# Half-width split of the activation hi/lo step between the Scalar and Vector engines, with doubled semaphore counts

A Trainium2 kernel in raw Bass, reviewed for correctness before it was run.

## The reference

~~~python
import numpy as np
import jax
import jax.numpy as jnp
def _softmax(x, axis=-1):
    return jax.nn.softmax(x, axis=axis)
def _gelu(x):
    return jax.nn.gelu(x, approximate=True)
def _silu(x):
    return jax.nn.silu(x)
def _sigmoid(x):
    return jax.nn.sigmoid(x)
def _layernorm(x, axis=-1, eps=1e-05):
    m = jnp.mean(x, axis=axis, keepdims=True)
    v = jnp.var(x, axis=axis, keepdims=True)
    return (x - m) / jnp.sqrt(v + eps)
def _scatter_add(tgt, idx, src, axis=0):
    return tgt.at[idx].add(src)
def _segment_sum(src, seg, n):
    return jax.ops.segment_sum(src, seg, n)
kernel_name = 'mk_cond_resid_d2_seqx_r8_a81c6f'
def setup_inputs(seed: int=0):
    np.random.seed(seed)
    _w = jnp.asarray
    def _rec_inputs():
        import jax
        import jax.numpy as jnp
        _rk = jax.random.key(seed)
        x = 7.22e-05 + 1 * jax.random.normal(jax.random.fold_in(_rk, 1), (128, 32, 128), jnp.float32)
        _lenS = 32 - jax.random.randint(jax.random.fold_in(_rk, 7), (128,), 0, max(1, 32 // 4) + 1, jnp.int32)
        _lenS2 = 32 - jax.random.randint(jax.random.fold_in(_rk, 8), (128,), 0, max(1, 32 // 4) + 1, jnp.int32)
        cond_8 = -0.104238 + 1.01173 * jax.random.normal(jax.random.fold_in(_rk, 11), (128, 8), jnp.float32)
        return (x, cond_8)
    x, cond_8 = _rec_inputs()
    def _L0_cond_setup():
        import jax, jax.numpy as jnp
        import numpy as np
        TOP_K = 2
        NUM_MOE_LAYERS = 12
        def _gemma_mlp(x, gate_w, up_w, down_w):
            g = jnp.einsum('bsh,hi->bsi', x, gate_w)
            u = jnp.einsum('bsh,hi->bsi', x, up_w)
            return jnp.einsum('bsi,ih->bsh', jax.nn.gelu(g, approximate=True) * u, down_w)
        key = jax.random.key(seed)
        ks = jax.random.split(key, 8)
        B, S, H, I, E = (32, 32, 128, 512, 8)
        std = 0.02
        return {'x': jax.random.normal(ks[0], (B, S, H), jnp.float32), 'router_logits': jax.random.normal(ks[1], (B, E), jnp.float32), 'skill_gate': jax.random.normal(ks[2], (E, H, I), jnp.float32) * std, 'skill_up': jax.random.normal(ks[3], (E, H, I), jnp.float32) * std, 'skill_down': jax.random.normal(ks[4], (E, I, H), jnp.float32) * std, 'shared_gate': jax.random.normal(ks[5], (H, I), jnp.float32) * std, 'shared_up': jax.random.normal(ks[6], (H, I), jnp.float32) * std, 'shared_down': jax.random.normal(ks[7], (I, H), jnp.float32) * std}
    _L0_cond_all = _L0_cond_setup()
    _L0_cond_in = {k: v for k, v in _L0_cond_all.items() if k in ('skill_gate', 'skill_up', 'skill_down', 'shared_gate', 'shared_up', 'shared_down')}
    del _L0_cond_all
    def _L1_cond_setup():
        import jax, jax.numpy as jnp
        import numpy as np
        R = 16
        ALPHA = 32.0
        SCALING = ALPHA / R
        key = jax.random.key(seed)
        ks = jax.random.split(key, 6)
        B, T, C, O, E = (16, 1500, 128, 128, 8)
        x = jax.random.normal(ks[0], (B, T, C), dtype=jnp.float32)
        w = jax.random.uniform(ks[1], (B, E), dtype=jnp.float32)
        W_base = jax.random.normal(ks[2], (O, C), dtype=jnp.float32) * 0.02
        b_base = jax.random.normal(ks[3], (O,), dtype=jnp.float32) * 0.02
        As = jax.random.normal(ks[4], (E, R, C), dtype=jnp.float32) * 0.02
        Bs = jax.random.normal(ks[5], (E, O, R), dtype=jnp.float32) * 0.02
        return {'x': x, 'w': w, 'W_base': W_base, 'b_base': b_base, 'As': As, 'Bs': Bs}
    _L1_cond_all = _L1_cond_setup()
    _L1_cond_in = {k: v for k, v in _L1_cond_all.items() if k in ('W_base', 'b_base', 'As', 'Bs')}
    del _L1_cond_all
    return {'x': x, 'cond_8': cond_8, 'L0_cond_skill_gate': _L0_cond_in['skill_gate'], 'L0_cond_skill_up': _L0_cond_in['skill_up'], 'L0_cond_skill_down': _L0_cond_in['skill_down'], 'L0_cond_shared_gate': _L0_cond_in['shared_gate'], 'L0_cond_shared_up': _L0_cond_in['shared_up'], 'L0_cond_shared_down': _L0_cond_in['shared_down'], 'L1_cond_W_base': _L1_cond_in['W_base'], 'L1_cond_b_base': _L1_cond_in['b_base'], 'L1_cond_As': _L1_cond_in['As'], 'L1_cond_Bs': _L1_cond_in['Bs']}
def reference(x, cond_8, L0_cond_skill_gate, L0_cond_skill_up, L0_cond_skill_down, L0_cond_shared_gate, L0_cond_shared_up, L0_cond_shared_down, L1_cond_W_base, L1_cond_b_base, L1_cond_As, L1_cond_Bs):
    import jax
    import jax.numpy as jnp
    def _L0_cond_ref(x, router_logits, skill_gate, skill_up, skill_down, shared_gate, shared_up, shared_down):
        import jax, jax.numpy as jnp
        import numpy as np
        TOP_K = 2
        NUM_MOE_LAYERS = 12
        def _gemma_mlp(x, gate_w, up_w, down_w):
            g = jnp.einsum('bsh,hi->bsi', x, gate_w)
            u = jnp.einsum('bsh,hi->bsi', x, up_w)
            return jnp.einsum('bsi,ih->bsh', jax.nn.gelu(g, approximate=True) * u, down_w)
        B = x.shape[0]
        E = skill_gate.shape[0]
        rw = jax.nn.softmax(router_logits.astype(jnp.float32), axis=-1)
        w, sel = jax.lax.top_k(rw, TOP_K)
        w = w / w.sum(axis=-1, keepdims=True)
        w = w.astype(x.dtype)
        scale = 1.0 / NUM_MOE_LAYERS
        w = scale * w + (1.0 - scale) * jax.lax.stop_gradient(w)
        dense_w = jnp.zeros((B, E), x.dtype).at[jnp.arange(B)[:, None], sel].add(w)
        def step(acc, params):
            g, u, d, we = params
            return (acc + we[:, None, None] * _gemma_mlp(x, g, u, d), None)
        out, _ = jax.lax.scan(step, jnp.zeros_like(x), (skill_gate, skill_up, skill_down, dense_w.T))
        out = out + _gemma_mlp(x, shared_gate, shared_up, shared_down)
        return out
    def _L1_cond_ref(x, w, W_base, b_base, As, Bs):
        import jax, jax.numpy as jnp
        import numpy as np
        R = 16
        ALPHA = 32.0
        SCALING = ALPHA / R
        out = jnp.einsum('btc,oc->bto', x, W_base) + b_base
        h = jnp.einsum('btc,erc->bter', x, As)
        lora = jnp.einsum('bter,eor,be->bto', h, Bs, w)
        return out + lora * SCALING
    x = x + _L0_cond_ref(x, cond_8, L0_cond_skill_gate, L0_cond_skill_up, L0_cond_skill_down, L0_cond_shared_gate, L0_cond_shared_up, L0_cond_shared_down)
    x = x + _L1_cond_ref(x, cond_8, L1_cond_W_base, L1_cond_b_base, L1_cond_As, L1_cond_Bs)
    return x
_drawn_inputs = setup_inputs
def setup_inputs(seed=0):
    import zlib
    import numpy as np
    out = dict(_drawn_inputs(seed))
    spreads = {}
    factors = {'L0_cond_skill_gate': 6.34,
     'L0_cond_skill_up': 6.284,
     'L0_cond_skill_down': 6.271,
     'L0_cond_shared_gate': 4.733,
     'L0_cond_shared_up': 4.652,
     'L0_cond_shared_down': 4.648,
     'L1_cond_b_base': 9.89}
    for name, (base, spread) in spreads.items():
        noise = np.random.default_rng([zlib.crc32(name.encode()), seed]).standard_normal(out[name].shape)
        drawn = base * np.exp(spread * noise) if base else spread * noise
        out[name] = jnp.asarray(drawn.astype(out[name].dtype))
    for name, factor in factors.items():
        out[name] = (out[name] * factor).astype(out[name].dtype)
    return out
~~~

## The kernel before

This version passed the check below.

Parts that the change does not touch are left out, as marked.

~~~python
from contextlib import ExitStack
import numpy as np
import concourse.bass as bass
from concourse import mybir
P = 128
B, S, H, I = 128, 32, 128, 512
E, K = 8, 2
R, LORA_SCALE = 16, 2.0
NUM_MOE_LAYERS = 12
T = 16
N = T * S
TILES = B // T
FULL = K * B // T
HALF = E - 1
UNITS = HALF + FULL
SLOTS = T * FULL + T // 2 * HALF
NB = I // P
FIRST = 2
LAST = TILES - FIRST
ALL = TILES + UNITS
MIXED = 2 * HALF
LATE = FIRST + MIXED
GU = 2 * I
WC = GU + NB * H
X_EARLY = 4
NC = 3
CH = WC // NC
C_TRI, C_ONE, C_STEP, C_TRI8, C_B, C_TILE, C_OWN, C_IOTA, C_ID, C_END = np.cumsum(
    [0, P, P, B // (T // 2), E * E, 1, UNITS, UNITS, SLOTS, P]).tolist()
C_EARLY = C_IOTA + E
# ... lines 31 to 49 left out
def moe_lora_kernel(nc, xT, cond, condT, skill_w, shared_w, lora_w, bias, const, outT):
    f32, f32r = mybir.dt.float32, mybir.dt.float32r
    i32, u32 = mybir.dt.int32, mybir.dt.uint32
    ALU, ACT, AX = mybir.AluOpType, mybir.ActivationFunctionType, mybir.AxisListType
    ENG = mybir.EngineType
    ds = bass.ds
    with ExitStack() as ctx:
        def sb(name, shape, dt=f32):
            return ctx.enter_context(nc.sbuf_tensor(name, shape, dt))
        def bank(name):
            return ctx.enter_context(nc.psum_tensor(name, [P, N], f32))
        def sem(name):
            return ctx.enter_context(nc.semaphore(name))
# ... lines 63 to 72 left out
        g = [sb(f"g{i}", [P, N]) for i in range(2)]
        a_hi = [sb(f"a_hi{j}", [P, N], f32r) for j in range(NB)]
        a_lo = [sb(f"a_lo{j}", [P, N], f32r) for j in range(NB)]
        lora_raw = sb("lora_raw", [P, 3 * P])
        lora_hi = sb("lora_hi", [P, 3 * P], f32r)
# ... lines 78 to 114 left out
        at_half = sb("at_half", [P, E])
        apart = sb("apart", [P, E])
        moved = sb("moved", [P, E])
        place = sb("place", [P, E])
        place_k = sb("place_k", [P, K, E])
        pos = sb("pos", [P, K])
        own = sb("own", [1, UNITS, E])
        owner = sb("owner", [1, E])
        past = sb("past", [1, UNITS, 2 * E - 1])
        expert_f = sb("expert_f", [1, UNITS])
        at_slot = sb("at_slot", [P, K, SLOTS], f32r)
        w_slot = sb("w_slot", [P, SLOTS])
        expert_i = sb("expert_i", [1, 32], i32)
        slot_i = sb("slot_i", [1, SLOTS], i32)
        pos_i = sb("pos_i", [1, B, K], i32)
        G = [bank("G0"), bank("G1")]
        U = [bank("U0"), bank("U1")]
        D = [bank("D0"), bank("D1")]
        HB, OB = bank("HB"), bank("OB")
        cond_in, const_in, const_rest_in = sem("cond_in"), sem("const_in"), sem("const_rest_in")
        x0_in, shared_in = sem("x0_in"), [sem(f"shared{k}_in") for k in range(NC)]
        x_in = [sem(f"x{t}_in") for t in range(1, TILES)]
        lora_in, bias_in, cond_er_in = sem("lora_in"), sem("bias_in"), sem("cond_er_in")
        raw_in = [sem("raw0_in"), sem("raw1_in")]
        negmax_ready, exp_done = sem("negmax_ready"), sem("exp_done")
        chosen_ready, counts_done = sem("chosen_ready"), sem("counts_done")
        rep_ready = sem("rep_ready")
        expert_ready, slots_ready = sem("expert_ready"), sem("slots_ready")
        tables_done, tables_ready = sem("tables_done"), sem("tables_ready")
        sh_hi_done, sh_lo_done = sem("sh_hi_done"), [sem(f"sh_lo{k}_done") for k in range(NC)]
        x_hi_done, x0_lo_done, x_lo_done = sem("x_hi_done"), sem("x0_lo_done"), sem("x_lo_done")
        lora_ready, lora_hi_done, lora_split = sem("lora_ready"), sem("lora_hi_done"), sem("lora_split")
        whi_done, gate_up_lo_done = sem("whi_done"), sem("gate_up_lo_done")
        full_down_lo_done, half_down_lo_done = sem("full_down_lo_done"), sem("half_down_lo_done")
        full_gathered, half_gathered = sem("full_gathered"), sem("half_gathered")
        gate_done, up_done, down_done = sem("gate_done"), sem("up_done"), sem("down_done")
        gelu_done, mul_done = sem("gelu_done"), sem("mul_done")
        ahi_done, alo_done = sem("ahi_done"), sem("alo_done")
        y_done = sem("y_done")
        pair_done, pairs_added = sem("pair_done"), sem("pairs_added")
        zhi_done, zlo_done = sem("zhi_done"), sem("zlo_done")
        h_done, hw_done = sem("h_done"), sem("hw_done")
        hhi_done, hlo_done = sem("hhi_done"), sem("hlo_done")
        o_done, out_ready = sem("o_done"), sem("out_ready")
        stored = [sem("stored0"), sem("stored1")]
        dve_step = sem("dve_step")
        block = ctx.enter_context(nc.Block())
        LORA_ORDER = [*range(FIRST, TILES - 1), 0, 1, TILES - 1]
        TAIL = {
            5: ((xg[0][:, 0, :], xg[0][:, 1, :]), G, (a_hi[2][:], a_lo[2][:])),
            6: ((xg[1][:, 0, :], xg[1][:, 1, :]), U, (a_hi[3][:], a_lo[3][:])),
            7: ((z_hi[1][:], z_lo[1][:]), (D[1], D[0]), (a_hi[0][:], a_lo[0][:])),
        }
        def cols(t, n=N):
            return ds(t * n, n)
        def rows(kind):
            return T // 2 if kind == "h" else T
        def steps_of(kind):
            return NB // 2 if kind == "h" else NB
        def first_step(v, kind):
            if kind == "h":
                return 3 * (v - FIRST) + NB * FIRST
            if kind == "m":
                return 3 * (v - FIRST - 1) + NB * FIRST + NB // 2
            if isinstance(v, int) and v < FIRST:
                return NB * v
            return NB * (v - LATE) + NB * FIRST + 3 * MIXED
        def number(v, kind):
            if kind == "f":
                return v - LATE + HALF + 1
            return half(v - FIRST) + 1
        def splits(kind):
            if kind == "h":
                return [(0, 1, 0), (1, 1, 1)]
            if kind == "m":
                return [(0, 0, 2), (1, 1, 0), (2, 1, 1), (3, 1, 2)]
            return [(0, 1, 0), (1, 1, 1), (2, 1, 2)]
        def first_slot(v, kind):
            if kind == "h":
                return (v - FIRST) * (T // 4) + FULL * T
            if kind == "m":
                return (v - FIRST - 1) * (T // 2)
            return (v - LATE + HALF) * T
        def half(r):
            return r // 2 if isinstance(r, int) else r >> 1
        @block.sync
        def _(sp):
            sp.dma_start(logits[:], cond).then_inc(cond_in, 16)
            def load_shared(k):
                c = slice(k * CH, (k + 1) * CH)
                sp.dma_start(w_raw[1][:, c], shared_w[:, c]).then_inc(shared_in[k], 16)
            sp.dma_start(const_sb[:, 0:C_EARLY], const[:, 0:C_EARLY]).then_inc(const_in, 16)
            load_shared(0)
            sp.dma_start(acc[:, 0:N], xT[:, 0:N]).then_inc(x0_in, 16)
            load_shared(1)
# ... lines 210 to 214 left out
                e = sp.value_load(expert_i[0:1, ds(v - FIRST, 1)], min_val=0, max_val=E - 1)
                if before == "h":
                    sp.wait_ge(half_down_lo_done, number(v - 2, before))
                elif before is not None:
                    sp.wait_ge(full_down_lo_done, number(v - 2, before))
                sp.dma_start(w_raw[par][:], skill_w[ds(e, 1)].rearrange("e p c -> p (e c)")
                             ).then_inc(raw_in[par], 16)
            sp.wait_ge(expert_ready, 1)
            fetch(2, 0)
            sp.wait_ge(sh_hi_done, NC)
            for k in range(NC):
                sp.wait_ge(sh_lo_done[k], 1)
            fetch(3, 1)
            sp.dma_start(lora_raw[:], lora_w).then_inc(lora_in, 16)
            sp.dma_start(bias_sb[:], bias).then_inc(bias_in, 16)
            for r in range(R):
                sp.dma_start(cond_er[r:P:R, :], condT).then_inc(cond_er_in, 16)
            with sp.Fori(4, 15, 2) as v:
                fetch(v, 0, "h")
                fetch(v + 1, 1, "m")
            fetch(16, 0, "h")
            fetch(17, 1, "m")
            with sp.Fori(18, 23, 2) as v:
                fetch(v, 0, "f")
                fetch(v + 1, 1, "f")
            fetch(24, 0, "f")
            for n, t in enumerate(LORA_ORDER):
                sp.wait_ge(out_ready, n + 1)
                sp.dma_start(outT[:, t * N:(t + 1) * N], out_sb[n % 2]).then_inc(stored[n % 2], 16)
            sp.wait_ge(stored[0], 16 * (TILES // 2))
            sp.wait_ge(stored[1], 16 * (TILES // 2))
        @block.tensor
        def _(pe):
            def product(out, lhs, rhs, start, stop):
                pe.matmul(out, lhs[0], rhs[0], start=start, stop=False)
                pe.matmul(out, lhs[0], rhs[1], start=False, stop=False)
                return pe.matmul(out, lhs[1], rhs[0], start=False, stop=stop)
            def down(v, par, kind, ring, j, w):
                if j == 0:
                    if not (isinstance(v, int) and v < 2):
                        pe.wait_ge(y_done, v - 1)
                    if kind != "s":
                        pe.wait_ge(half_down_lo_done if kind == "h" else full_down_lo_done, number(v, kind))
                    elif isinstance(v, int) and v == 0:
                        pe.wait_ge(sh_lo_done[2], 1)
                    elif isinstance(v, int) and v == 1:
                        pe.wait_ge(tables_ready, 1)
                pe.wait_ge(alo_done, first_step(v, kind) + j + 1)
                blocks, n = NB // steps_of(kind), rows(kind) * S
                for i in range(blocks):
                    b = blocks * j + i
                    c = slice(GU + b * H, GU + (b + 1) * H)
                    a = (ring + j) % NB
                    last = product(D[par][:, 0:n], (w[0][:, c], w[1][:, c]),
                                   (a_hi[a][:, i * n:(i + 1) * n], a_lo[a][:, i * n:(i + 1) * n]),
                                   start=b == 0, stop=b == NB - 1)
                if b == NB - 1:
                    last.then_inc(down_done, 1)
            def unit(v, par, this, before, ring, t=None, buf=None, after_step=()):
                w = (sh_hi, sh_lo) if this == "s" else (w_hi[par], w_lo[par])
                w_before = (sh_hi, sh_lo) if before == "s" else (w_hi[1 - par], w_lo[1 - par])
                blocks, n = NB // steps_of(this), rows(this) * S
                if this != "s":
                    r = v - FIRST
                    x = xg_half if this == "h" else xg[buf]
                    rhs = (x[:, 0, :], x[:, 1, :])
                    pe.wait_ge(half_gathered if this == "h" else full_gathered, number(v, this))
                else:
                    rhs = tuple(x_hl[:, ds(t * T, T), k, :] for k in range(2))
                for j in range(steps_of(this)):
                    q = first_step(v, this) + j
                    first = isinstance(v, int) and q < 2
                    if blocks * j % 2 == 0 and this != "s":
                        pe.wait_ge(gate_up_lo_done, 2 * r + 1 + blocks * j // 2)
                    if j % 2 == 0 and isinstance(v, int) and v == 0:
                        pe.wait_ge(sh_lo_done[j // 2], 1)
                    if not first:
                        pe.wait_ge(gelu_done, q - 1)
                    for i in range(blocks):
                        c = 2 * (blocks * j + i) * P
                        last = product(G[j % 2][:, i * n:(i + 1) * n], (w[0][:, c:c + P], w[1][:, c:c + P]),
                                       rhs, True, True)
                    last.then_inc(gate_done, 1)
                    if not first:
                        pe.wait_ge(alo_done, q - 1)
                    for i in range(blocks):
                        c = 2 * (blocks * j + i) * P + P
                        last = product(U[j % 2][:, i * n:(i + 1) * n], (w[0][:, c:c + P], w[1][:, c:c + P]),
                                       rhs, True, True)
                    last.then_inc(up_done, 1)
                    if j >= 2:
                        down(v, par, this, ring, j - 2, w)
                    elif before is not None:
                        k = steps_of(before)
                        down(v - 1, 1 - par, before, (ring - k) % NB, k - 2 + j, w_before)
                    for k, f, args in after_step:
                        if k == j:
                            f(*args)
            lora = [(lora_hi[:, k * P:(k + 1) * P], lora_lo[:, k * P:(k + 1) * P]) for k in range(3)]
            def lora_in_products(n, z, banks, reused=False):
                pe.wait_ge(zlo_done, n + 1)
                if reused:
                    pe.wait_ge(hlo_done, n)
                    pe.wait_ge(out_ready, n)
                product(banks[0][:], lora[0], z, True, True).then_inc(h_done, 1)
                product(banks[1][:], lora[1], z, True, False)
            def lora_out_product(n, h, banks):
                pe.wait_ge(hlo_done, n + 1)
                product(banks[1][:], lora[2], h, False, True).then_inc(o_done, 1)
            pe.wait_ge(const_in, 16)
            pe.wait_ge(chosen_ready, 1)
            pe.matmul(HB[:, 0:E], const_sb[:, C_TRI:C_ONE], chosen[:], start=True, stop=True)
            pe.matmul(HB[:, E:2 * E], const_sb[:, C_ONE:C_STEP], chosen[:], start=True, stop=True
                      ).then_inc(counts_done, 1)
            def table_products():
                pe.wait_ge(slots_ready, 1)
                pe.wait_ge(rep_ready, 2)
                for k in range(K):
                    for part in range(2):
                        pe.matmul(OB[:, 0:SLOTS], w_rep[:, part, k, :], at_slot[:, k, :],
                                  start=k + part == 0, stop=k + part == K)
                for k in range(K):
                    pe.matmul(HB[:, 0:SLOTS], b_rep[:], at_slot[:, k, :], start=k == 0, stop=k == K - 1)
                for k in range(K):
                    last = pe.matmul(D[1][:, k * B:(k + 1) * B], pos_rep[:, k, :], ident[:],
                                     start=True, stop=True)
                last.then_inc(tables_done, 1)
            pe.wait_ge(x_hi_done, 1)
            pe.wait_ge(x0_lo_done, 1)
            unit(0, 0, "s", None, 0, t=0, after_step=[(1, table_products, ())])
            pe.wait_ge(x_hi_done, 2)
            pe.wait_ge(x_lo_done, 1)
# ... lines 347 to 374 left out
            down(30, 0, "s", 2, 2, (sh_hi, sh_lo))
            pe.wait_ge(gelu_done, first_step(ALL, "s"))
            lora_in_products(5, *TAIL[5][0:2])
            down(30, 0, "s", 2, 3, (sh_hi, sh_lo))
            lora_in_products(6, *TAIL[6][0:2])
            lora_out_product(4, (h_hi[:], h_lo[:]), (HB, OB))
            lora_in_products(7, *TAIL[7][0:2])
            lora_out_product(5, TAIL[5][2], TAIL[5][1])
            lora_out_product(6, TAIL[6][2], TAIL[6][1])
            lora_out_product(7, TAIL[7][2], TAIL[7][1])
        @block.scalar
        def _(act):
            act.wait_ge(negmax_ready, 1)
            act.activation(expd[:], logits[:], ACT.Exp, bias=negmax[:, 1:2], scale=1.0,
                           accum_out=expsum[:, 0:1]).then_inc(exp_done, 1)
            act.activation(gelu_unused[:], negmax[:, 1:2], ACT.Gelu_apprx_tanh)
            def split_x(t):
                act.wait_ge(x0_in if t == 0 else x_in[t - 1], 16)
                act.activation(x_hl[:, t * T:(t + 1) * T, 0, :],
                               acc[:, t * N:(t + 1) * N].rearrange("p (b s) -> p b s", s=S), ACT.Copy
                               ).then_inc(x_hi_done, 1)
            for k in range(NC):
                act.wait_ge(shared_in[k], 16)
                c = slice(k * CH, (k + 1) * CH)
                act.activation(sh_hi[:, c], w_raw[1][:, c], ACT.Copy).then_inc(sh_hi_done, 1)
                if k == 0:
                    split_x(0)
            for t in range(1, X_EARLY):
                split_x(t)
            def split_weights(v, par, k):
                if k == 0:
                    act.wait_ge(raw_in[par], 16 * half(v - FIRST) + 16)
                c = slice(k * CH, (k + 1) * CH)
                act.activation(w_hi[par][:, c], w_raw[par][:, c], ACT.Copy).then_inc(whi_done, 1)
            def unit(v, par, this="s", ring=2, nxt=False, between=(), after_step=()):
                for j in range(steps_of(this)):
                    q = first_step(v, this) + j
                    first = isinstance(v, int) and q < 2
                    act.wait_ge(gate_done, q + 1)
                    if not first:
                        act.wait_ge(mul_done, q - 1)
                    act.activation(g[j % 2][:], G[j % 2][:], ACT.Gelu_apprx_tanh).then_inc(gelu_done, 1)
                    for k, on, chunk in splits(this) if nxt else ():
                        if k == j:
                            split_weights(v + on, (par + on) % 2, chunk)
                    for k, f, args in between:
                        if k == j:
                            f(*args)
                    act.wait_ge(mul_done, q + 1)
                    act.activation(a_hi[(ring + j) % NB][:], U[j % 2][:], ACT.Copy).then_inc(ahi_done, 1)
                    for k, f, args in after_step:
                        if k == j:
                            f(*args)
            def split_z(n, t, out, reused=False):
                if isinstance(t, int) and t < FIRST:
                    act.wait_ge(pairs_added, LAST + t)
                else:
                    act.wait_ge(y_done, t + UNITS + 1)
                if reused:
                    act.wait_ge(o_done, n - 1)
                act.activation(out, acc[:, cols(t)], ACT.Copy).then_inc(zhi_done, 1)
            def split_h(n, out, h_bank, reused=False):
                act.wait_ge(hw_done, n + 1)
                if reused:
                    act.wait_ge(o_done, n)
                act.activation(out, h_bank[:], ACT.Copy).then_inc(hhi_done, 1)
            def output(n, par, o_bank, reused=True):
                act.wait_ge(o_done, n + 1)
                if reused:
                    act.wait_ge(stored[par], 16 * half(n))
                act.activation(out_sb[par], o_bank[:], ACT.Identity, bias=bias_sb[:, 0:1], scale=1.0
                               ).then_inc(out_ready, 1)
            def lora_steps(v, par):
                n = v - 26
                between = []
                if n > 0:
                    between = [(0, split_h, (n - 1, h_hi[:], HB, n > 1)),
                               (2, output, (n - 1, 1 - par, OB, n > 2))]
                return dict(between=between,
                            after_step=[(1, split_z, (n, v - 24, z_hi[par][:], n > 1))])
            def tables():
                act.wait_ge(tables_done, 1)
                act.activation(slot_i[:], HB[0:1, 0:SLOTS], ACT.Copy, scale=float(2 * S))
                act.activation(pos_i[:].rearrange("p b k -> p k b"),
                               D[1][0:1, 0:K * B].rearrange("p (k b) -> p k b", k=K), ACT.Copy,
                               scale=float(S)).then_inc(tables_ready, 1)
            unit(0, 0, ring=0, between=[((t - X_EARLY) // 2, split_x, (t,)) for t in range(X_EARLY, TILES)] + [(2, tables, ())])
            unit(1, 1, ring=0, nxt=True)
            unit(2, 0, "h", ring=0, nxt=True)
            with act.Fori(3, 12, 4) as v:
                unit(v, 1, "m", ring=2, nxt=True)
                unit(v + 1, 0, "h", ring=2, nxt=True)
                unit(v + 2, 1, "m", ring=0, nxt=True)
                unit(v + 3, 0, "h", ring=0, nxt=True)
            unit(15, 1, "m", nxt=True)
            with act.Fori(16, 23, 2) as v:
                unit(v, 0, "f", nxt=True)
                unit(v + 1, 1, "f", nxt=True)
            unit(24, 0, "f")
            def split_lora():
                act.wait_ge(lora_ready, 1)
                act.activation(lora_hi[:], lora_raw[:], ACT.Copy).then_inc(lora_hi_done, 1)
            unit(25, 1, between=[(0, split_lora, ())])
            act.wait_ge(bias_in, 16)
# ... lines 479 to 492 left out
        def _(dve):
# ... lines 494 to 525 left out
            def split_shared(k):
                dve.wait_ge(sh_hi_done, k + 1)
                c = slice(k * CH, (k + 1) * CH)
                dve.tensor_tensor(sh_lo[:, c], w_raw[1][:, c], sh_hi[:, c].bitcast(f32), ALU.subtract
                                  ).then_inc(sh_lo_done[k], 1)
            split_shared(0)
            dve.wait_ge(x_hi_done, 1)
            dve.tensor_tensor(x_hl[:, 0:T, 1, :], acc[:, 0:N].rearrange("p (b s) -> p b s", s=S),
                              x_hl[:, 0:T, 0, :].bitcast(f32), ALU.subtract).then_inc(x0_lo_done, 1)
            rank, length = HB[:, 0:E], HB[:, E:2 * E]
            tri = const_sb[:, C_TRI8:C_B].rearrange("p (e f) -> p e f", f=E)
# ... lines 537 to 547 left out
            seen(counted)
            left = step(dve.tensor_tensor(odd[:], counts[:, :, 0], counts[:, :, 1], ALU.subtract))
            ranked = step(dve.scalar_tensor_tensor(rest[:], counts[:, :, 1], -float(T), rank, ALU.mult, ALU.add))
            seen(left)
            masked = step(dve.tensor_tensor(before[:, 0], tri, odd[:].unsqueeze(1).to_broadcast([P, E, E]), ALU.mult))
            seen(spread)
            dve.tensor_tensor(w_rep[:, 1], w_all, w_rep[:, 0].bitcast(f32), ALU.subtract).then_inc(rep_ready, 1)
            seen(masked)
            ordered = step(dve.reduce_sum(odd_before[:], before[:, 0], AX.X))
# ... lines 557 to 559 left out
            seen(halved)
            filled = step(dve.tensor_tensor(fulls[:], counts[:, :, 0], halves[:], ALU.subtract))
            inside = step(dve.scalar_tensor_tensor(in_half[:], rest[:], 0.0, halves[:], ALU.is_ge, ALU.mult))
            seen(filled)
            masked = step(dve.tensor_tensor(before[:, 1], tri, fulls[:].unsqueeze(1).to_broadcast([P, E, E]), ALU.mult))
            seen(masked)
            seen(step(dve.reduce_sum(start[:], before[:, 1], AX.X)))
            near = step(dve.scalar_tensor_tensor(at_full[:], start[:], float(T), rank, ALU.mult, ALU.add))
            seen(near)
            seen(step(dve.scalar_tensor_tensor(apart[:], at_half[:], float(SLOTS - T // 2), at_full[:], ALU.add, ALU.subtract)))
            seen(step(dve.tensor_tensor(moved[:], in_half[:], apart[:], ALU.mult)))
            seen(step(dve.tensor_tensor(place[:], at_full[:], moved[:], ALU.add)))
            seen(step(dve.tensor_tensor(place_k[:], hot[:], place[:].unsqueeze(1).to_broadcast([P, K, E]), ALU.mult)))
            placed = step(dve.reduce_sum(pos[:], place_k[:], AX.X))
            seen(placed)
            dve.wait_ge(const_rest_in, 16)
            for k in range(K):
                dve.tensor_scalar(at_slot[:, k, :], const_sb[:, C_IOTA:C_ID], pos[:, k:k + 1], None, ALU.is_equal)
            dve.tensor_copy(pos_rep[:], pos[:].unsqueeze(2).to_broadcast([P, K, P])).then_inc(slots_ready, 1)
            def experts():
                tables = (1, UNITS, E)
                owned = step(dve.tensor_tensor(
                    own[:], const_sb[0:1, C_OWN:C_IOTA].unsqueeze(2).to_broadcast(tables),
                    odd_before[0:1, :].unsqueeze(1).to_broadcast(tables), ALU.is_equal))
                named = step(dve.scalar_tensor_tensor(
                    owner[:], const_sb[0:1, C_IOTA:C_IOTA + E], float(1 - E), halves[0:1, :], ALU.add, ALU.mult))
                dve.tensor_tensor(
                    past[:, :, 0:E - 1], const_sb[0:1, C_TILE:C_OWN].unsqueeze(2).to_broadcast([1, UNITS, E - 1]),
                    start[0:1, 1:E].unsqueeze(1).to_broadcast([1, UNITS, E - 1]), ALU.is_ge)
                seen(named)
                seen(step(dve.tensor_tensor(
                    past[:, :, E - 1:], own[:], owner[:].unsqueeze(1).to_broadcast(tables), ALU.mult)))
                seen(step(dve.reduce_sum(expert_f[:], past[:], AX.X)))
                dve.tensor_copy(expert_i[:, 0:UNITS], expert_f[:]).then_inc(expert_ready, 1)
            def slot_weights():
                dve.wait_ge(tables_done, 1)
                return step(dve.tensor_copy(w_slot[:], OB[:, 0:SLOTS]))
            def split_weights(v, par, k):
                dve.wait_ge(whi_done, NC * (v - FIRST) + k + 1)
                c = slice(k * CH, (k + 1) * CH)
                dve.tensor_tensor(w_lo[par][:, c], w_raw[par][:, c], w_hi[par][:, c].bitcast(f32),
                                  ALU.subtract).then_inc(full_down_lo_done if k == 2 else gate_up_lo_done, 1)
            def unit(v, par, this="s", ring=2, between=(), after_step=()):
                for j in range(steps_of(this)):
                    q = first_step(v, this) + j
                    dve.wait_ge(gelu_done, q + 1)
                    dve.wait_ge(up_done, q + 1)
                    dve.tensor_tensor(U[j % 2][:], g[j % 2][:], U[j % 2][:], ALU.mult).then_inc(mul_done, 1)
                    for k, f, args in between:
                        if k == j:
                            f(*args)
                    dve.wait_ge(ahi_done, q + 1)
                    a = (ring + j) % NB
                    dve.tensor_tensor(a_lo[a][:], U[j % 2][:], a_hi[a][:].bitcast(f32), ALU.subtract
                                      ).then_inc(alo_done, 1)
                    for k, f, args in after_step:
                        if k == j:
                            f(*args)
            def finish_routed(v, par, kind):
                m, slot = rows(kind), first_slot(v, kind)
                dve.wait_ge(down_done, v + 1)
                dve.tensor_tensor(y[:, ds(slot * S, m * S)].rearrange("p (b s) -> p b s", s=S),
                                  D[par][:, 0:m * S].rearrange("p (b s) -> p b s", s=S),
                                  w_slot[:, ds(slot, m)].unsqueeze(2).to_broadcast([P, m, S]),
                                  ALU.mult).then_inc(y_done, 1)
            def finish_shared(v, par, t):
                dve.wait_ge(down_done, v + 1)
                if not (isinstance(v, int) and v < FIRST):
                    dve.wait_ge(pairs_added, TILES if t == TILES - 1 else t - FIRST + 1)
                dve.tensor_tensor(acc[:, cols(t)], D[par][:], acc[:, cols(t)], ALU.add).then_inc(y_done, 1)
            def split_z(n, t, out, z_high):
                dve.wait_ge(zhi_done, n + 1)
                dve.tensor_tensor(out, acc[:, cols(t)], z_high.bitcast(f32), ALU.subtract
                                  ).then_inc(zlo_done, 1)
            def weigh_h(n, t, h_bank):
                dve.wait_ge(h_done, n + 1)
                dve.tensor_tensor(h_bank[:].rearrange("p (b s) -> p b s", s=S),
                                  h_bank[:].rearrange("p (b s) -> p b s", s=S),
                                  cond_er[:, ds(t * T, T)].unsqueeze(2).to_broadcast([P, T, S]),
                                  ALU.mult).then_inc(hw_done, 1)
            def split_h(n, out, h_high, h_bank):
                dve.wait_ge(hhi_done, n + 1)
                dve.tensor_tensor(out, h_bank[:], h_high.bitcast(f32), ALU.subtract).then_inc(hlo_done, 1)
            def split_steps(v, par, this, nxt):
                return [(k, split_weights, (v + on, (par + on) % 2, chunk))
                        for k, on, chunk in splits(this) if not (nxt == "h" and on == 1 and chunk == 2)]
            def mixed(v, ring, nxt="h"):
                if nxt == "h" and isinstance(v, int) and v == 3:
                    two_before = (finish_shared, (1, 1, 1))
                else:
                    two_before = (finish_routed, (v - 2, 1, "m"))
                unit(v, 1, "m", ring, [(0, *two_before)] + split_steps(v, 1, "m", nxt) +
                     [(3, finish_routed, (v - 1, 0, "h"))])
            def half_unit(v, ring):
                unit(v, 0, "h", ring, split_steps(v, 0, "h", "m"))
            def full(v, par, before="f"):
                unit(v, par, "f", 2, split_steps(v, par, "f", "f") + [(3, finish_routed, (v - 1, 1 - par, before))])
            unit(0, 0, ring=0, between=[(0, experts, ()), (1, split_shared, (2,))])
            weighed = slot_weights()
            unit(1, 1, ring=0, between=split_steps(1, 1, "s", "h") + [(3, finish_shared, (0, 0, 0))])
            half_unit(2, 0)
            seen(weighed)
# ... lines 662 to 685 left out
            def split_lora():
                dve.wait_ge(lora_hi_done, 1)
                dve.tensor_tensor(lora_lo[:], lora_raw[:], lora_hi[:].bitcast(f32), ALU.subtract
                                  ).then_inc(lora_split, 1)
            unit(25, 1, between=[(1, finish_routed, (24, 0, "f")), (2, split_lora, ())])
# ... lines 691 to 715 left out
        def _(pool):
# ... lines 717 to 719 left out
            pool.tensor_tensor(sh_lo[:, CH:2 * CH], w_raw[1][:, CH:2 * CH], sh_hi[:, CH:2 * CH].bitcast(f32),
                               ALU.subtract).then_inc(sh_lo_done[1], 1)
            pool.wait_ge(const_rest_in, 16)
            pool.tensor_copy(ident[:], const_sb[:, C_ID:C_END]).then_inc(rep_ready, 1)
            for t in range(1, TILES):
                pool.wait_ge(x_hi_done, t + 1)
                pool.tensor_tensor(x_hl[:, t * T:(t + 1) * T, 1, :],
                                   acc[:, t * N:(t + 1) * N].rearrange("p (b s) -> p b s", s=S),
                                   x_hl[:, t * T:(t + 1) * T, 0, :].bitcast(f32), ALU.subtract
                                   ).then_inc(x_lo_done, 1)
            pool.wait_ge(tables_ready, 1)
            pool.wait_ge(x0_lo_done, 1)
            pool.wait_ge(x_lo_done, TILES - 1)
            def gather(v, kind, buf=None, after=None, its="m"):
                if after is not None:
                    its = "h" if kind == "h" else its
                    pool.wait_ge(up_done, first_step(after, its) + steps_of(its))
                _, row = nc.values_load_multi_w_load_instructions(
                    slot_i[0:1, ds(first_slot(v, kind), rows(kind))], engines=[ENG.Pool],
                    min_val=0, max_val=(B - 1) * 2 * S,
                    skip_runtime_bounds_check_because="the slots hold 64 times a batch row's number")
                flat = x_hl[:].rearrange("p b k s -> p (b k s)")
                x = xg_half if kind == "h" else xg[buf]
                for i in range(rows(kind)):
                    last = pool.tensor_copy(x[:, :, i * S:(i + 1) * S],
                                            flat[:, ds(row[i], 2 * S)].rearrange("p (k s) -> p k s", s=S))
                last.then_inc(half_gathered if kind == "h" else full_gathered, 1)
            def split_down(v):
                c = slice(2 * CH, 3 * CH)
                pool.wait_ge(whi_done, NC * (v - FIRST) + NC)
                pool.wait_ge(gate_up_lo_done, 2 * (v - FIRST) + 2)
                pool.tensor_tensor(w_lo[0][:, c], w_raw[0][:, c], w_hi[0][:, c].bitcast(f32),
                                   ALU.subtract).then_inc(half_down_lo_done, 1)
            gather(2, "h")
            gather(3, "m", 0)
# ... lines 755 to 797 left out
_OUT = "out_dram"
def kernel(**inputs):
# ... lines 800 to 803 left out
    def packed(gate, up, down):
        lead = gate.shape[:-2]
        gate = gate.reshape(*lead, H, NB, 1, P)
        up = up.reshape(*lead, H, NB, 1, P)
        both = np.concatenate([gate, up], axis=-2).reshape(*lead, H, GU)
        down = np.moveaxis(down.reshape(*lead, NB, P, H), -3, -2).reshape(*lead, P, NB * H)
        return np.ascontiguousarray(np.concatenate([both, down], axis=-1))
    a = {n: np.asarray(v) for n, v in inputs.items()}
# ... lines 812 to 825 left out
    aps = {n: nc.dram_tensor(n, v.shape, mybir.dt.from_np(v.dtype), kind="ExternalInput").ap()
           for n, v in arrays.items()}
    outT = nc.dram_tensor(_OUT, (H, B * S), mybir.dt.float32, kind="ExternalOutput").ap()
# ... lines 829 to 832 left out
~~~

## The change

Each step turns the product left in `U[j % 2]` into a rounded high part `a_hi` on the Scalar engine and a remainder `a_lo` on the Vector engine. The change cuts both operations into two 256-column halves, so that the Vector engine can subtract the first half while the Scalar engine copies the second. `ahi_done` and `alo_done` now rise twice per step, and the waits in the Vector and Tensor engines are rescaled to match. The aim is to shorten the serial chain from multiply to down-projection.

~~~diff
--- before.py
+++ after.py
@@ -158,8 +158,9 @@
         o_done, out_ready = sem("o_done"), sem("out_ready")
         stored = [sem("stored0"), sem("stored1")]
         dve_step = sem("dve_step")
         block = ctx.enter_context(nc.Block())
+        HALVES = [slice(0, N // 2), slice(N // 2, N)]
         LORA_ORDER = [*range(FIRST, TILES - 1), 0, 1, TILES - 1]
         TAIL = {
             5: ((xg[0][:, 0, :], xg[0][:, 1, :]), G, (a_hi[2][:], a_lo[2][:])),
             6: ((xg[1][:, 0, :], xg[1][:, 1, :]), U, (a_hi[3][:], a_lo[3][:])),
@@ -258,9 +259,9 @@
                     elif isinstance(v, int) and v == 0:
                         pe.wait_ge(sh_lo_done[2], 1)
                     elif isinstance(v, int) and v == 1:
                         pe.wait_ge(tables_ready, 1)
-                pe.wait_ge(alo_done, first_step(v, kind) + j + 1)
+                pe.wait_ge(alo_done, 2 * (first_step(v, kind) + j + 1))
                 blocks, n = NB // steps_of(kind), rows(kind) * S
                 for i in range(blocks):
                     b = blocks * j + i
                     c = slice(GU + b * H, GU + (b + 1) * H)
@@ -295,9 +296,9 @@
                         last = product(G[j % 2][:, i * n:(i + 1) * n], (w[0][:, c:c + P], w[1][:, c:c + P]),
                                        rhs, True, True)
                     last.then_inc(gate_done, 1)
                     if not first:
-                        pe.wait_ge(alo_done, q - 1)
+                        pe.wait_ge(alo_done, 2 * (q - 1))
                     for i in range(blocks):
                         c = 2 * (blocks * j + i) * P + P
                         last = product(U[j % 2][:, i * n:(i + 1) * n], (w[0][:, c:c + P], w[1][:, c:c + P]),
                                        rhs, True, True)
@@ -420,9 +421,11 @@
                     for k, f, args in between:
                         if k == j:
                             f(*args)
                     act.wait_ge(mul_done, q + 1)
-                    act.activation(a_hi[(ring + j) % NB][:], U[j % 2][:], ACT.Copy).then_inc(ahi_done, 1)
+                    for c in HALVES:
+                        act.activation(a_hi[(ring + j) % NB][:, c], U[j % 2][:, c], ACT.Copy
+                                       ).then_inc(ahi_done, 1)
                     for k, f, args in after_step:
                         if k == j:
                             f(*args)
             def split_z(n, t, out, reused=False):
@@ -607,12 +610,13 @@
                     dve.tensor_tensor(U[j % 2][:], g[j % 2][:], U[j % 2][:], ALU.mult).then_inc(mul_done, 1)
                     for k, f, args in between:
                         if k == j:
                             f(*args)
-                    dve.wait_ge(ahi_done, q + 1)
                     a = (ring + j) % NB
-                    dve.tensor_tensor(a_lo[a][:], U[j % 2][:], a_hi[a][:].bitcast(f32), ALU.subtract
-                                      ).then_inc(alo_done, 1)
+                    for i, c in enumerate(HALVES):
+                        dve.wait_ge(ahi_done, 2 * q + 1 + i)
+                        dve.tensor_tensor(a_lo[a][:, c], U[j % 2][:, c], a_hi[a][:, c].bitcast(f32),
+                                          ALU.subtract).then_inc(alo_done, 1)
                     for k, f, args in after_step:
                         if k == j:
                             f(*args)
             def finish_routed(v, par, kind):
~~~

## The check

The check is the build for the chip, then a run in the instruction-level simulator with its race detector on. The run must end, and the outputs must be finite and agree with the reference within bounds. The ways it can end:

A. it passes
B. a data race: two accesses to the same memory (SBUF, PSUM or DRAM) that nothing orders, a PSUM bank conflict among them
C. a semaphore race: a wait that different increments can meet, or an increment or clear that is not ordered with a wait and can change what the wait sees
D. deadlock or hang: instructions wait on each other for ever, whether the build finds the cycle, the simulator stops, or the run times out
E. NaN or inf turns up in an output or on the way
F. wrong values: finite, but they differ from the reference by more than the check allows
G. a read of memory that was never written or still holds another tile's data, or an access out of bounds
H. the build refuses the kernel: no space, an operand or instruction that the hardware rules do not allow, or a check of the builder such as low-precision accumulation
I. the chip stops the program with an error

## The review, before the run

**Counts.** `ahi_done` rises by 2 per step. Before half i the Vector engine waits `2 * q + 1 + i`, which is 2q+1 and then 2q+2. Only the Scalar engine raises it, in order, so each value names exactly one half.

`alo_done` also rises by 2 per step. `down` needs steps 0..q complete and waits `2 * (first_step(v, kind) + j + 1)`, which is correct. The up product needs the previous user of `U[j % 2]`, step q-2, to be finished. It waits `2 * (q - 1)`, which is also correct.

There are 8 + 42 + 60 = 110 steps, so the final count is 220. `cond_er_in` already reaches 256 in the version that passed, so the range is safe. Loop-variable expressions are only multiplied and added, as `first_step` already does. The elided parts show no changed lines; an unscaled wait left there is a small risk.

**Deadlock.** The Scalar engine issues both halves back to back with no wait between them. The Vector engine therefore always gets its second increment, and no new cycle appears.

**SBUF reuse.** The Scalar engine writes `a_hi[..][:, 256:512]` while the Vector engine reads `a_hi[..][:, 0:256]`. These bytes are disjoint. Ring slot q-4 is free because `mul_done` for q follows `up_done` for q, and the Tensor engine issued `down` for q-4 before that up product. The tail's use of `a_hi[0]`, `a_hi[2]` and `a_hi[3]` still follows the last `down` calls through `h_done`.

**Shapes and values.** N is 512 and the halves are 256 columns. For the "h" kind each half is one block (n = 256); for the other kinds it is half of one block. The two halves cover every column, the dtypes are unchanged, and the arithmetic is identical per element. Nothing unwritten is read.

**PSUM, the place that deserves the least trust.** `U[0]` and `U[1]` are each one `[P, N]` fp32 tensor: 512 × 4 bytes = 2 KiB, exactly one bank on all four quadrants. Both halves of `U[j % 2]` therefore share a bank.

Before the change, every access to that bank was serial:
- the Tensor engine wrote it;
- the Vector multiply followed, after `up_done`;
- the Scalar copy followed, after `mul_done`;
- the Vector subtract followed, after `ahi_done` for the whole copy;
- the next Tensor write followed, after `alo_done`.

Now the Scalar engine issues its second copy, reading `U[j % 2][:, 256:512]`, right after the first. The first copy's increment releases `dve.wait_ge(ahi_done, 2 * q + 1)`, and the Vector engine then reads `U[j % 2][:, 0:256]`. No semaphore orders that subtract against the second copy.

The overlap is real in time. By the skill's cost formulas the Scalar half takes about (172 + 256) / 1.2 ≈ 357 ns and the Vector half about (120 + 256) / 0.96 ≈ 392 ns. In unit 0, steps 0 and 1 put `experts` and `split_shared` in front of the subtract. Steps 2 and 3 have nothing there, so the two reads run together.

The columns are disjoint and both accesses are reads, so no value is endangered in the ordinary sense. The Trainium skill's page on PSUM says that is not enough. Two different engines on one bank and quadrant collide even when both only read and their columns are disjoint, and the readers mostly get wrong data. The rule is to guard by bank, not by address.

The rest of the visible kernel follows that rule. `tables` reads `HB` and `D[1]` while `slot_weights` reads `OB`, and `HB` passes between engines through `hw_done`, `hhi_done` and `hlo_done`.

The remaining doubt is whether the race detector counts read against read in one bank. If it tracks only overlapping bytes or needs a write, everything else checks out and the kernel passes. A repair would make the first subtract wait for `2 * q + 2`, or place the halves in different banks.

Chances: A 25, B 67, C 2, D 2, E 0.5, F 1.5, G 0.5, H 1, I 0.5.

Forecast: B

## The result

The version failed with a data race.

~~~text
PsumBankConflict: PSUM bank conflict (core 0): DVE READ(U0) and the earlier Activation READ(U0) both use PSUM bank 2, partitions 0-31, and nothing orders them: the earlier instruction is Activation instruction #14 and engine DVE is only synchronized with Activation instructions through #13. Two engines may not access one 2048-byte PSUM bank within the same 32-partition quadrant at the same time, reads included and whether or not their bytes overlap (here partitions 0-127 on Activation and 0-127 on DVE): the bank is one single-ported RAM per partition and the hardware does not arbitrate. On trn2 the NEFF runs to completion and NRT reports TRAINIUM_NC_ERROR_TYPE_PSUM_COLLISION (NRT_EXEC_COMPLETED_WITH_ERR, code 1004), a colliding read can return corrupted data and a colliding Activation or DVE write is mostly dropped; measured for every pairing of a PE write, an Activation read or write and a DVE read or write in one block, clean across quadrants and across banks. Order the two with a semaphore wait, or put them on different banks. (neuron-cc's scheduler fences such pairs, in a pass concourse does not run; Tile serializes the accesses to each PSUM bank.)
Prior Instruction I-1511 : ACT Activation out=[dt.float32r@a_hi0_set+256:[[512, 128], [1, 256]]] in=[dt.float32@U0_set+256:[[512, 128], [1, 256]], 0, 1, 0] func=ActivationFunctionType.Copy  update:S[ahi_done]++1
Current Instruction I-2207 : DVE TensorTensor wait:S[ahi_done]>=1 out=[dt.float32r@a_lo0_set:[[512, 128], [1, 256]]] in=[dt.float32@U0_set:[[512, 128], [1, 256]], dt.float32@a_hi0_set:[[512, 128], [1, 256]]] op=AluOpType.subtract  update:S[alo_done]++1
~~~

## The repair

A later version passed the same check. Against the failing version:

~~~diff
--- before.py
+++ after.py
@@ -291,19 +291,19 @@
                         pe.wait_ge(sh_lo_done[j // 2], 1)
                     if not first:
                         pe.wait_ge(gelu_done, q - 1)
                     for i in range(blocks):
                         c = 2 * (blocks * j + i) * P
                         last = product(G[j % 2][:, i * n:(i + 1) * n], (w[0][:, c:c + P], w[1][:, c:c + P]),
                                        rhs, True, True)
                     last.then_inc(gate_done, 1)
                     if not first:
-                        pe.wait_ge(alo_done, 2 * (q - 1))
+                        pe.wait_ge(mul_done, q - 1)
                     for i in range(blocks):
                         c = 2 * (blocks * j + i) * P + P
                         last = product(U[j % 2][:, i * n:(i + 1) * n], (w[0][:, c:c + P], w[1][:, c:c + P]),
                                        rhs, True, True)
                     last.then_inc(up_done, 1)
                     if j >= 2:
                         down(v, par, this, ring, j - 2, w)
                     elif before is not None:
                         k = steps_of(before)
@@ -407,29 +407,29 @@
                     act.wait_ge(raw_in[par], 16 * half(v - FIRST) + 16)
                 c = slice(k * CH, (k + 1) * CH)
                 act.activation(w_hi[par][:, c], w_raw[par][:, c], ACT.Copy).then_inc(whi_done, 1)
             def unit(v, par, this="s", ring=2, nxt=False, between=(), after_step=()):
                 for j in range(steps_of(this)):
                     q = first_step(v, this) + j
                     first = isinstance(v, int) and q < 2
                     act.wait_ge(gate_done, q + 1)
                     if not first:
-                        act.wait_ge(mul_done, q - 1)
+                        act.wait_ge(alo_done, 2 * (q - 1))
                     act.activation(g[j % 2][:], G[j % 2][:], ACT.Gelu_apprx_tanh).then_inc(gelu_done, 1)
                     for k, on, chunk in splits(this) if nxt else ():
                         if k == j:
                             split_weights(v + on, (par + on) % 2, chunk)
                     for k, f, args in between:
                         if k == j:
                             f(*args)
                     act.wait_ge(mul_done, q + 1)
                     for c in HALVES:
-                        act.activation(a_hi[(ring + j) % NB][:, c], U[j % 2][:, c], ACT.Copy
+                        act.activation(a_hi[(ring + j) % NB][:, c], g[j % 2][:, c], ACT.Copy
                                        ).then_inc(ahi_done, 1)
                     for k, f, args in after_step:
                         if k == j:
                             f(*args)
             def split_z(n, t, out, reused=False):
                 if isinstance(t, int) and t < FIRST:
                     act.wait_ge(pairs_added, LAST + t)
                 else:
                     act.wait_ge(y_done, t + UNITS + 1)
@@ -601,26 +601,26 @@
                 dve.wait_ge(whi_done, NC * (v - FIRST) + k + 1)
                 c = slice(k * CH, (k + 1) * CH)
                 dve.tensor_tensor(w_lo[par][:, c], w_raw[par][:, c], w_hi[par][:, c].bitcast(f32),
                                   ALU.subtract).then_inc(full_down_lo_done if k == 2 else gate_up_lo_done, 1)
             def unit(v, par, this="s", ring=2, between=(), after_step=()):
                 for j in range(steps_of(this)):
                     q = first_step(v, this) + j
                     dve.wait_ge(gelu_done, q + 1)
                     dve.wait_ge(up_done, q + 1)
-                    dve.tensor_tensor(U[j % 2][:], g[j % 2][:], U[j % 2][:], ALU.mult).then_inc(mul_done, 1)
+                    dve.tensor_tensor(g[j % 2][:], g[j % 2][:], U[j % 2][:], ALU.mult).then_inc(mul_done, 1)
                     for k, f, args in between:
                         if k == j:
                             f(*args)
                     a = (ring + j) % NB
                     for i, c in enumerate(HALVES):
                         dve.wait_ge(ahi_done, 2 * q + 1 + i)
-                        dve.tensor_tensor(a_lo[a][:, c], U[j % 2][:, c], a_hi[a][:, c].bitcast(f32),
+                        dve.tensor_tensor(a_lo[a][:, c], g[j % 2][:, c], a_hi[a][:, c].bitcast(f32),
                                           ALU.subtract).then_inc(alo_done, 1)
                     for k, f, args in after_step:
                         if k == j:
                             f(*args)
             def finish_routed(v, par, kind):
                 m, slot = rows(kind), first_slot(v, kind)
                 dve.wait_ge(down_done, v + 1)
                 dve.tensor_tensor(y[:, ds(slot * S, m * S)].rearrange("p (b s) -> p b s", s=S),
                                   D[par][:, 0:m * S].rearrange("p (b s) -> p b s", s=S),
~~~

## Which parts matter

Each of these was run through the same check:

- only the part of the repair at lines 300 to 300 (from `pe.wait_ge(alo_done, 2 * (q - 1))`) of the failing version: failed with a data race ("PsumBankConflict: PSUM bank conflict (core 0): PE WRITE(U0) and the earlier Activation READ(U0) both use PSUM bank 2, partitions 0-31, and nothing orders them: the earlier instruction is Activation instruction #14 and engine PE is only synchronized with Activation instructions through #10. Two engines may not access one 2048-byte PSUM bank within the same 32-partition quadrant at the same time, reads included and whether or not their bytes overlap (here partitions 0-127 on Activation and 0-127 on PE): the bank is one single-ported RAM per partition and t")
- only the part of the repair at lines 416 to 416 (from `act.wait_ge(mul_done, q - 1)`) of the failing version: failed with a data race, as before
- only the part of the repair at lines 426 to 426 (from `act.activation(a_hi[(ring + j) % NB][:, c], U[j % 2][:, c], ACT.Copy`) of the failing version: passed the check
- only the part of the repair at lines 610 to 610 (from `dve.tensor_tensor(U[j % 2][:], g[j % 2][:], U[j % 2][:], ALU.mult).the`) of the failing version: failed with a data race, as before
- only the part of the repair at lines 617 to 617 (from `dve.tensor_tensor(a_lo[a][:, c], U[j % 2][:, c], a_hi[a][:, c].bitcast`) of the failing version: gave wrong values ("output 0 (128, 32, 128): relative error 1.198e+00 (under 2e-2 is asked for); farthest at (107, 5, 94): 4.835896968841553 for -21.48904037475586")

## Why

**The lines.** The Scalar engine now issues two copies per step, both reading the same PSUM tensor: `act.activation(a_hi[(ring + j) % NB][:, c], U[j % 2][:, c], ACT.Copy`. The Vector engine's first half waits only for the first copy, `dve.wait_ge(ahi_done, 2 * q + 1 + i)`, and then reads `U[j % 2][:, c]` as well. Each `U` tensor is 512 fp32 columns, one 2048-byte bank, so cutting the columns in two does not cut the bank in two.

**The message.** The Vector instruction waits for `S[ahi_done]>=1`. Since 2q + 1 + i = 1, this is q = 0, i = 0: step 0 of unit 0, first half. The earlier Scalar instruction writes `a_hi0_set+256` and reads `U0_set+256`, so it is the second copy of that step, number 14. The first copy directly precedes it in the code, so it is number 13, and its increment satisfies the wait. That gives "only synchronized with Activation instructions through #13". The two reads touch different columns of bank 2 in the same quadrants, and nothing orders them.

Before the change one copy raised `ahi_done` once and the subtract waited for it, so the bank changed hands serially.

**The repair.** The product moves into SBUF. The multiply writes `g` (line 610), the copies read `g` (426) and the subtract reads `g` (617). Within a step, only the multiply then touches `U` after the Tensor engine, so the two half operations share no bank. This cures the conflict and keeps the overlap.

The runs of parts separate the roles:

- Line 426 alone passed. The Scalar engine leaves `U`, which is enough to remove the conflict. But `a_hi` is then the rounded GELU, not the rounded product, while `a_lo` is `U` minus that value. Their sum is still the product up to rounding, which fits the pass. `a_lo` is no longer small, however, and `product` omits the low-times-low term, so precision should suffer. How much was not run.
- Line 617 alone removes the conflict from the other side, but subtracts a rounded product from the bare GELU. It gave wrong values.
- Line 610 alone leaves both engines reading `U`, and the race stayed.
- Line 416 alone only changes what a later GELU waits for, and the race stayed. In the full repair it makes the overwrite of `g` wait for the subtracts that read it.
- Line 300 alone lets the Tensor engine overwrite `U` once the multiply is done, and it raced with the Scalar read. It is sound only when the multiply is the last reader of `U`. It is a relaxation, not part of the cure.

So 426 removes the reported race. Lines 610 and 617 belong with it to make `a_hi` and `a_lo` a true high and low part of the product. No run shows whether the repair passes without 416 or 300. In code order the subtract of step q precedes the multiply of step q + 1, which the Scalar engine awaits before the GELU of step q + 2, so 416 may already be implied.

## On a chip

Yes, wherever the two reads overlap in time: the Trainium skill's PSUM page reports that a Scalar read and a Vector read on one bank and quadrant raised the collision error on every measured execute, disjoint columns included, with colliding reads mostly returning wrong data and the run ending in status 1004. The tool message agrees on the error and the status, and says that a colliding read can return corrupted data. This kernel was not run on a chip, so which steps would really overlap in time is not shown.

## The review in hindsight

The review was right. The deciding step was to size `U[j % 2]` at one full bank, then note that the first copy's increment releases the subtract while the second copy still reads: "No semaphore orders that subtract against the second copy."

The timing argument estimates overlap in time and says nothing of which pair the tool would name. It set steps 0 and 1 aside because `experts` and `split_shared` stand in front of the subtract, and pointed to steps 2 and 3. The tool reported step 0. It judged by what the semaphores order, and the work in `experts` adds no wait on the second copy. The estimated durations bear on harm on a chip; they were not needed for the forecast.

The suggested repairs, waiting for `2 * q + 2` or separate banks, were not run. The first would also give up the overlap the change was after. The review did not consider moving the product to SBUF, which is what the passing version does.

## What to carry to other kernels

When an operation on a PSUM tile is split so that two engines can work on different columns at once, check the banks and quadrants, not the bytes: reads by two engines in one bank and quadrant count as a conflict. For each partial increment, ask what the producing engine does next and whether that still touches the bank the consumer is about to open. If the overlap is wanted, one way is to move the shared operand to SBUF; then check what orders the next overwrite of that SBUF buffer, and before relaxing a wait on the old PSUM buffer check that its other readers have moved. A single edited line that passes a tolerance check may still have changed what a high/low pair means.
